# A change to a kernel

A Trainium2 kernel in raw Bass. Each change is traced through the code before it is run; then its result is given, and at the end why.

## The kernel

This version passes the check below. Parts that the changes do not touch are left out, as marked.

~~~python
from contextlib import ExitStack
import concourse.bass as bass
from concourse import mybir
P = 128
F32 = mybir.dt.float32
F32R = mybir.dt.float32r
I32 = mybir.dt.int32
U16 = mybir.dt.uint16
BF16 = mybir.dt.bfloat16
ALU = mybir.AluOpType
ACT = mybir.ActivationFunctionType
AX = mybir.AxisListType
ds = bass.ds
FAR = 1.0e30
EPS = 1.0e-5
# ... lines 16 to 21 stand in the diff
        self.const = sem("pre_const")
        self.zeros = sem("pre_zeros")
        self.rows = sem("pre_rows")
        self.rows2 = sem("pre_rows2")
        self.floats = sem("pre_floats")
        self.turned = sem("pre_turned")
        self.extremes = sem("pre_extremes")
        self.extremes_turned = sem("pre_extremes_turned")
        self.best = sem("pre_best")
        self.row = sem("pre_row")
# ... lines 32 to 40 stand in the diff
        self.chain = sem("pre_chain")
class AdjSems:
    def __init__(self, sem):
        self.self_hot = sem("adj_self_hot")
        self.hot = sem("adj_hot")
        self.mm = sem("adj_mm")
        self.evac = sem("adj_evac")
        self.turned = sem("adj_turned")
        self.copied = sem("adj_copied")
# ... lines 50 to 54 left out
        self.dinv = sem("adj_dinv")
# ... lines 56 to 59 left out
        self.root = sem("ln0_root")
        self.norm = sem("ln0_norm")
        self.act = sem("ln0_act")
        self.chain = sem("ln0_chain")
# ... lines 64 to 73 stand in the diff
        self.mm = sem("rel_mm")
        self.ybuf = sem("rel_ybuf")
        self.yout = sem("rel_yout")
# ... lines 77 to 83 stand in the diff
        self.low = sem("sum_low")
        self.mm = sem("sum_mm")
        self.yhigh = sem("sum_yhigh")
        self.ylow = sem("sum_ylow")
        self.ymm = sem("sum_ymm")
        self.ofree = sem("sum_ofree")
# ... lines 90 to 94 left out
        self.turned = sem(f"{name}_turned")
# ... lines 96 to 103 left out
class Transform:
    def __init__(self, sems, first, tiles):
        self.copied, self.turned, self.high, self.low, self.mm, self.ohigh, self.ofree = sems
        self.first, self.last = first, first + tiles
class Aggregation:
# ... lines 109 to 115 stand in the diff
            self.norm, self.act = sem(f"{name}_norm"), sem(f"{name}_act")
        if residual and normed:
            self.stat, self.root = sem(f"{name}_stat"), sem(f"{name}_root")
# ... lines 119 to 122 left out
def gnn_stack(nc, A, out):
    x, src, dst, rel = A["x"], A["src"], A["dst"], A["edge_type_34"]
    N, D = x.shape
    E = src.shape[0]
    NR = A["L1_gnn_W_rel"].shape[0]
    KB = D // P
    KG = KB // 2
    HF = D // 2
    NT = -(-N // P)
    NP = NT * P
    EC = -(-E // P)
    ECP = -(-(EC + QUAD - 1) // QUAD) * QUAD
# ... lines 135 to 141 stand in the diff
    assert D % (2 * P) == 0 and NT % 2 == 0 and NR % 2 == 0 and KB == 6 and ELAST > 0
    x_state = nc.dram_tensor("x_state", (NP, D), F32).ap()
    h_table = nc.dram_tensor("h_table", (NP, D), F32).ap()
    records = nc.dram_tensor("records", (P * RC, 2), I32).ap()
    messages = nc.dram_tensor("messages", (YROWS, D), F32).ap()
    inv_table = nc.dram_tensor("inv_table", (NP * NR, 1), F32).ap()
    with ExitStack() as ctx:
        def sb(name, shape, dt):
            return ctx.enter_context(nc.sbuf_tensor(name, shape, dt))
        def sem(name):
            return ctx.enter_context(nc.semaphore(name))
        adj = sb("adj", [P, NT, NP], U16)
        h_act = sb("h_act", [P, NT, D], F32)
        xw = sb("xw", [P, 2, NT, D], F32R)
        w_a = sb("w_a", [P, 2, KB, D], F32R)
        w_raw = sb("w_raw", [P, KB, D], F32)
        agg_w = sb("agg_w", [P, 2, NT, P], F32R)[:]
        h_t = sb("h_t", [P, 2, KB, P], F32R)
        rows = sb("rows", [P, 4, D], F32)
        bias = rows[:, 3, :]
        iota_n = sb("iota_n", [P, NP], U16)
        ident = sb("ident", [P, P], F32)
        ones = sb("ones", [P, P], F32)
        ident_bf = sb("ident_bf", [P, P], BF16)
        ones_r = sb("ones_r", [P, 2], F32R)
        consts = sb("consts", [P, 3], F32)
# ... lines 168 to 179 stand in the diff
        ctl_col = sb("ctl_col", [1, NT], I32)
        ctl_low = sb("ctl_low", [1, 1], I32)
        deg = sb("deg", [P, NT], F32)
        dinv = sb("dinv", [P, NT], F32)
        att = sb("att", [P, 2, NT], F32)
        att_two = sb("att_two", [P, 2, 1], F32)
        seg_max = sb("seg_max", [P, 2, NT], F32)
        stats = sb("stats", [P, 2, 6], F32)
# ... lines 188 to 200 stand in the diff
        raw_flat = w_raw[:].rearrange("p k d -> p (k d)")
        n_eq = NR * ECP
        run_count = h_flat[:, 0:n_eq]
        eq_rel = raw_flat[:, 0:n_eq // 2].bitcast(BF16)
        eq_tile = h_flat[:, 0:NT * ECP].rearrange("p (t j) -> p t j", t=NT)
        eq_work = h_flat[:, NT * ECP:2 * NT * ECP].rearrange("p (t j) -> p t j", t=NT)
# ... lines 207 to 217 left out
            return xtile if n in ("L2a", "L2b") else rows[:, u, :]
# ... lines 219 to 231 left out
        work_f = h_flat[:, work0 + ECP:work0 + 2 * ECP]
        col_no = h_flat[:, work0 + 2 * ECP:work0 + 3 * ECP]
        before = h_flat[:, work0 + 3 * ECP:work0 + 3 * ECP + P]
        ps = ctx.enter_context(nc.psum_tensor("ps", [P, 8, 512], F32))
# ... lines 236 to 239 left out
        def turn_group(g):
            return ps[:, turn_bank[g], 0:2 * P]
        def acc_out(u):
            return ps[:, 2 + 2 * u:4 + 2 * u, 0:HF]
        def halves(ap):
            return ap.rearrange("p (h n) -> p h n", h=2)
# ... lines 246 to 251 stand in the diff
        x_land = [sem(f"x_land{u}") for u in range(2)]
        x_copy, zeroed = sem("x_copy"), sem("zeroed")
        rec_slot = [sem(f"rec_slot{k}") for k in range(4)]
        rec_back = sem("rec_back")
        inv_store = sem("inv_store")
        turn_taken = sem("turn_taken")
        C = AdjSems(sem)
        LN = NormSems(sem)
        STAGES = ("L0a", "L0b", "L1", "L2a", "L2b", "L3")
        t_sems = [sem(f"t_{n}") for n in ("copied", "turned", "high", "low", "mm", "ohigh", "ofree")]
        g_sems = [sem(f"g_{n}") for n in ("high", "low", "mm", "ofree")]
        RESID = ("L0b", "L1", "L2b", "L3")
        T = {n: Transform(t_sems, i * NT, NT) for i, n in enumerate(STAGES)}
        G = {n: Aggregation(sem, "g" + n, g_sems, i * NT, NT, n in RESID, n != "L3", n in ("L2a", "L2b"))
             for i, n in enumerate(STAGES)}
        S = {n: ScoreSems(sem, "s" + n) for n in ("L2a", "L2b")}
        R = RelSems(sem)
        y_store = [sem(f"y_store{u}") for u in range(2)]
        Q = SumSems(sem)
        y_land = [sem(f"y_land{b}") for b in range(QUAD)]
        block = ctx.enter_context(nc.Block())
        BIAS = {"L0a": "L0_gnn_b1", "L0b": "L0_gnn_b2", "L1": "L1_gnn_b_gcn", "L2a": "L2_gnn_b1", "L2b": "L2_gnn_b2",
# ... lines 274 to 277 left out
        BH = NT // 2
# ... lines 279 to 290 left out
        def column(c0, q, q0, k, last=ECP - 1):
# ... lines 292 to 302 left out
        def _(sp):
# ... lines 304 to 314 left out
            at = E
            while at < ECP * P:
                n = min(ECP * P - at, 3 * 80)
# ... lines 318 to 324 stand in the diff
                  .then_inc(w_land[h], 16)
            def dense_weights(n, w):
# ... lines 327 to 335 stand in the diff
                    sp.wait_ge(T[n].turned, KG * T[n].last)
                    sp.dma_start(x_place(n, 0), x_state[0:P, :]).then_inc(x_land[0], 16)
                def one(t, u, more, _):
                    xtile = x_place(n, u)
                    if more or n in S:
# ... lines 341 to 365 left out
            sp.wait_ge(C.inv, NT)
            sp.dma_start(inv_table.rearrange("(t p r) a -> p t (r a)", p=P, r=NR), inv_cnt).then_inc(inv_store, 16)
            sp.wait_ge(x_copy, 16)
            sp.wait_ge(zeroed, 16 * 3)
            sp.wait_ge(C.turned, NT)
            for u in range(2):
                sp.dma_start(rows[:, 1 + u, :], x_state[u * P:(u + 1) * P, :]).then_inc(x_land[u], 16)
            with sp.Fori(1, NT // 2) as i:
                for u in range(2):
# ... lines 375 to 383 stand in the diff
            with sp.Fori(1, NR) as r:
                for h in range(2):
                    sp.wait_ge(w_low, r * 2 + (w_no["rel"] * 2 - 1 + h))
                    sp.dma_start(w_raw[:, 3 * h:3 * h + 3, :],
                                 w_rel[ds(r, 1), 3 * h * P:3 * (h + 1) * P, :].rearrange("a (k p) d -> p (a k) d", p=P))\
# ... lines 389 to 395 stand in the diff
                    for b in range(QUAD):
                        j = column(c0, q, q0, b)
                        sp.wait_ge(Q.ylow, q * QUAD + b + 1)
                        sp.dma_start(w_raw[:, b, :], messages[ds(j * P, P), :])\
                          .then_inc(y_land[b], 16)
# ... lines 401 to 407 stand in the diff
                sp.wait_ge(G[last].ofree, G[last].last + 2)
                if n == "L2a":
                    sp.wait_ge(G[last].norm, NT)
# ... lines 411 to 423 stand in the diff
        def _(pool):
            pool.memset(stage_b, -1).then_inc(pre.pads, 1)
            pool.memset(agg_f, 0.0).then_inc(pre.zeros, 1)
            pool.memset(ident[:], 0.0).then_inc(pre.const, 1)
            pool.memset(before[:], 1.0).then_inc(pre.const, 1)
            pool.memset(ones[:], 1.0).then_inc(pre.const, 1)
            pool.memset(ones_r[:].bitcast(F32), 1.0).then_inc(pre.const, 1)
            pool.memset(consts[:, 0:1], EPS).then_inc(pre.const, 1)
            pool.memset(consts[:, 1:2], FAR).then_inc(pre.const, 1)
            pool.iota(consts[:, 2:3], pattern=[[1, 1]], base=CH, channel_multiplier=RC,
                      allow_small_or_imprecise_dtypes=True).then_inc(pre.const, 1)
            pool.iota(iota_n[:], pattern=[[1, NP]], base=0, channel_multiplier=0,
                      allow_small_or_imprecise_dtypes=True).then_inc(pre.const, 1)
            pool.iota(node_of[:], pattern=[[P, NT]], base=0, channel_multiplier=1,
                      allow_small_or_imprecise_dtypes=True).then_inc(pre.const, 1)
            pool.iota(col_no, pattern=[[1, ECP]], base=0, channel_multiplier=0,
                      allow_small_or_imprecise_dtypes=True).then_inc(pre.const, 1)
            pool.iota(col_up, pattern=[[1, ECP]], base=1, channel_multiplier=0,
# ... lines 442 to 458 stand in the diff
                pool.wait_ge(rec_slot[k], 16 * turn)
                pool.sem_inc(turn_taken, 1)
                pool.tensor_copy(rec_stage[:, k, :], rec_out[:, ds(j, 1), :].rearrange("p a w -> p (a w)"))\
                    .then_inc(pre.rec_copy, 1)
                pool.wait_ge(pre.rec_copy, j + 1)
                pool.sem_inc(turn_taken, 1)
                pool.indirect_dma_start(out=records, out_offset=bass.IndirectOffsetOnAxis(rec_stage[:, k, 0:1], 0),
                                        in_=rec_stage[:, k, 1:3], in_offset=None).then_inc(rec_slot[k], 16)
            with pool.Fori(0, (EC - 1) // 4) as i:
                for k in range(4):
                    put(4 * i + k, k, i)
            for j in range((EC - 1) // 4 * 4, EC):
                put(j, j % 4, j // 4)
            for k in range(4):
# ... lines 473 to 520 stand in the diff
            def split_high(n, slot, after, count):
                act.wait_ge(after, count)
                for h in range(2):
                    act.wait_ge(w_land[h], n * 16 + 16)
                    act.activation(w_slot[slot][:, 0, 3 * h:3 * h + 3, :], w_raw[:, 3 * h:3 * h + 3, :], ACT.Copy)\
                       .then_inc(w_high, 1)
            def turn_high(s, t, busy):
                for g in range(KG):
                    act.wait_ge(s.turned, KG * t + (g + 1))
                    if busy:
                        act.wait_ge(s.mm, KG * t + (g + 1 - KG))
                    act.activation(h_t[:, 0, 2 * g:2 * g + 2, :], turn_group(g).rearrange("p (k n) -> p k n", k=2), ACT.Copy)\
                       .then_inc(s.high, 1)
            def transform(n):
                s = T[n]
                turn_high(s, s.first, False)
                def one(t, u, more, _):
# ... lines 538 to 542 left out
                    if n in S:
                        act.wait_ge(S[n].kept, t + 1)
                        act.wait_ge(S[n].best, 2 * t)
                        for k in range(2):
                            act.activation(pen[:, k, :], adj[:, ds(t, 1), k * (NP // 2):(k + 1) * (NP // 2)]
                                           .rearrange("p a n -> p (a n)"), ACT.Relu,
                                           bias=consts[:, 1:2], scale=-FAR).then_inc(S[n].pen, 1)
# ... lines 550 to 556 left out
            def agg_gcn(n):
                g = G[n]
                def high(t, busy):
# ... lines 560 to 571 left out
            def agg_gat(n, following):
                g, s = G[n], S[n]
                def weights(t, busy):
                    act.wait_ge(s.row, t + 1)
                    for k in range(2):
                        if busy:
                            act.wait_ge(g.low, 2 * t + (2 * g.first + k - 1))
                        for b in range(BH):
                            ins = act.activation(logit[k][:, b, :], score_row(t, 0), ACT.Identity,
                                                 bias=att_s[:, BH * k + b:BH * k + b + 1])
# ... lines 582 to 585 left out
                    for k in range(2):
                        act.wait_ge(s.mask, 2 * t + (k + 1))
                        if busy:
                            act.wait_ge(g.mm, 2 * t + (2 * g.first + k - 1))
                        act.activation(agg_w[:, 0, BH * k:BH * (k + 1), :], logit[k], ACT.Copy).then_inc(g.high, 1)
                act.wait_ge(s.turned, 1)
                weights(0, False)
                split_high(w_no[following], 0, T[n].mm, KG * T[n].last)
                def one(t, u, more, _):
                    if more:
                        weights(t + 1, True)
# ... lines 597 to 603 stand in the diff
                act.wait_ge(C.turned, t)
                act.activation(adj_t, ps_flat[:, 0:NP], ACT.Copy, accum_out=deg[:, ds(t, 1)]).then_inc(C.evac, 1)
                act.wait_ge(C.turned, t + 1)
                act.activation(adj[:, :, ds(t * P, P)], ps_flat[:, 3 * 512:3 * 512 + NP].rearrange("p (s d) -> p s d", d=P),
                               ACT.Copy).then_inc(C.copied, 1)
            act.wait_ge(C.evac, NT)
            act.activation(small[:, 7, 0:NT], deg[:], ACT.Sqrt).then_inc(C.root, 1)
            split_high(w_no["L0a"], 0, C.evac, NT)
            tile_pairs(act, lambda t, u, more, _: root_and_relu(LN, t, True))
            transform("L0a")
            split_high(w_no["L0b"], 0, T["L0a"].mm, KG * T["L0a"].last)
            agg_gcn("L0a")
            transform("L0b")
            split_high(w_no["rel"], 0, T["L0b"].mm, KG * T["L0b"].last)
# ... lines 618 to 635 stand in the diff
                    act.wait_ge(Q.mm, KG * t)
                    act.activation(h_t[:, 0, 2 * g:2 * g + 2, :], turn_group(g).rearrange("p (k n) -> p k n", k=2), ACT.Copy)\
                       .then_inc(Q.high, 1)
            def sum_tile(t, more):
                q0, q1, c0 = quads(act, t)
                with act.Fori(q0, q1) as q:
                    for k in range(QUAD):
                        act.wait_ge(y_land[k], q * 16 + 16)
                        act.wait_ge(Q.ymm, q * QUAD + (k + 1))
# ... lines 645 to 660 left out
            agg_gcn("L3")
        @block.vector
        def _(dve):
            done = [0]
            def link(ins):
                done[0] += 1
# ... lines 667 to 674 stand in the diff
            def turn_low(s, t):
                for g in range(KG):
                    dve.wait_ge(s.high, KG * t + (g + 1))
                    dve.tensor_tensor(h_t[:, 1, 2 * g:2 * g + 2, :], turn_group(g).rearrange("p (k n) -> p k n", k=2),
                                      h_t[:, 0, 2 * g:2 * g + 2, :].bitcast(F32), ALU.subtract).then_inc(s.low, 1)
            def transform(n):
                s = T[n]
                def copy(t, u):
                    dve.tensor_copy(rows[:, u, :], tile_rows(h_act, t)).then_inc(s.copied, 1)
# ... lines 684 to 689 left out
                def one(t, u, more, two):
# ... lines 691 to 696 left out
                    ins = dve.scalar_tensor_tensor(
                        halves(tile_rows(xw[:, 1], t)), acc_out(u), 1.0 if n in S else dinv[:, ds(t, 1)],
                        halves(tile_rows(xw[:, 0], t).bitcast(F32)), ALU.mult, ALU.subtract)
                    if n in S:
                        dve.wait_ge(S[n].kept, t + 1)
                        dve.sem_inc(turn_taken, 1)
                        for k in range(2):
                            ins = dve.tensor_tensor_reduce(halves(att_junk[k]), acc_out(u), halves(att_rows[k]),
                                                           1.0, 0.0, ALU.mult, ALU.add, att_two[:, k, :])
                    ins.then_inc(s.ofree, 1)
                    if n in S:
# ... lines 708 to 711 left out
                        for k in range(2):
                            at = slice(k * (NP // 2), (k + 1) * (NP // 2))
# ... lines 714 to 731 left out
            def finish(n, t, u):
# ... lines 733 to 739 left out
                ins = dve.scalar_tensor_tensor(halves(tile_rows(h_act, t)), acc_out(u), scale, halves(bias),
# ... lines 741 to 756 left out
            def agg_gcn(n):
                g = G[n]
                def low(t):
                    for k in range(2):
                        dve.wait_ge(g.high, 2 * t + (2 * g.first + k + 1))
                        b = slice(BH * k, BH * (k + 1))
                        dve.tensor_tensor(agg_w[:, 1, b, :], adj[:, b, ds(t * P, P)], agg_f[:, 0, b, :], ALU.subtract)\
                           .then_inc(g.low, 1)
# ... lines 765 to 771 stand in the diff
                    finish(n, t, u)
                tile_pairs(dve, one)
            def agg_gat(n, following):
                g, s = G[n], S[n]
                dve.wait_ge(s.turned, 1)
# ... lines 777 to 782 left out
                def weights(t):
# ... lines 784 to 797 left out
                    for k in range(2):
                        dve.wait_ge(g.high, 2 * t + (2 * g.first + k + 1))
                        b = slice(BH * k, BH * (k + 1))
                        dve.tensor_tensor(agg_w[:, 1, b, :], logit[k], agg_f[:, 0, b, :], ALU.subtract).then_inc(g.low, 1)
                diagonals(0)
                weights(0)
# ... lines 804 to 810 stand in the diff
                    if two:
                        dve.wait_ge(s.row, t + 2)
# ... lines 813 to 819 stand in the diff
            dve.wait_ge(pre.rows2, 96)
            dve.tensor_copy(float_b, stage_b).then_inc(pre.floats, 1)
            dve.wait_ge(pre.turned, 1)
            dve.tensor_copy(edge[:, :, 0:P], ps[:, 0, 0:3 * P].rearrange("p (a n) -> p a n", a=3))
            link(dve.tensor_copy(edge[:, :, P:ECP], ps[:, 1, 0:96].rearrange("p (a n) -> p a n", a=3)))
# ... lines 825 to 829 left out
            for k, cols in enumerate((col_up, col_down)):
                link(dve.tensor_tensor(eq_work, eq_tile, cols.unsqueeze(1).broadcast_to([P, NT, ECP]), ALU.mult))
                ins = dve.tensor_reduce(small[:, 0, NT * k:NT * (k + 1)], eq_work, AX.X, ALU.max)
# ... lines 833 to 856 left out
            upto, own, n_ch, c_end, c_beg, base = (small[:, 2 + k, 0:NR] for k in range(6))
# ... lines 858 to 861 left out
            ahead, total = ps[:, 4, 0:NR], ps[:, 4, 64:64 + NR]
# ... lines 863 to 868 left out
            link(dve.tensor_tensor(c_beg, c_end, n_ch, ALU.subtract))
            link(dve.scalar_tensor_tensor(base, c_beg, float(P), ahead, ALU.mult, ALU.add))
            link(dve.tensor_scalar(base, base, -1.0, None, ALU.add))
            link(dve.tensor_tensor(base[:, 1:NR], base[:, 1:NR], upto[:, 0:NR - 1], ALU.subtract))
            link(dve.tensor_tensor(run3, run3, base.unsqueeze(2).broadcast_to([P, NR, ECP]), ALU.add))
            link(dve.tensor_tensor(run_count, run_count, eq_rel, ALU.mult))
# ... lines 875 to 888 stand in the diff
            link(dve.tensor_copy(place_i, work_f))
            dve.tensor_scalar(lane_i, place_i, P - 1, None, ALU.bitwise_and)
            link(dve.tensor_scalar(chunk_i, place_i, 7, None, ALU.arith_shift_right))
            dve.tensor_copy(lane_f, lane_i)
            link(dve.tensor_copy(chunk_f, chunk_i))
            link(dve.scalar_tensor_tensor(lane_f, lane_f, float(RC), chunk_f, ALU.mult, ALU.add))
            link(dve.tensor_scalar(chunk_f, edge[:, 2, :], 0.0, consts[:, 2:3], ALU.is_lt, ALU.mult))
# ... lines 896 to 902 stand in the diff
                dve.wait_ge(C.turned, t)
                dve.tensor_scalar(self_hot[:, 0:NP], iota_n[:], node_of[:, ds(t, 1)], None, ALU.is_equal)\
                   .then_inc(C.self_hot, 1)
                q0, q1, c0 = quads(dve, t)
                with dve.Fori(q0, q1) as q:
                    for k in range(QUAD):
                        j = column(c0, q, q0, k)
                        o = oh[:, k % 2]
                        dve.wait_ge(C.mm, q * QUAD + (k + 1))
# ... lines 912 to 934 left out
            transform("L0a")
            split_low(w_no["L0b"], 0)
            agg_gcn("L0a")
            dve.wait_ge(G["L0a"].act, NT)
            transform("L0b")
            split_low(w_no["rel"], 0)
# ... lines 941 to 963 stand in the diff
            dve.tensor_copy(rows[:, 0, :], tile_rows(h_act, 0)).then_inc(Q.copied, 1)
            turn_low(Q, 0)
            def sum_tile(t, more):
                if more:
                    dve.wait_ge(Q.turned, KG * t + KG)
                    dve.tensor_copy(rows[:, 0, :], tile_rows(h_act, t + 1)).then_inc(Q.copied, 1)
                q0, q1, c0 = quads(dve, t)
# ... lines 971 to 1000 left out
        def _(pe):
            def turn(s, tile):
                for g in range(KG):
                    for k in (2 * g, 2 * g + 1):
                        ins = pe.transpose(turn_out(k), tile[:, k * P:(k + 1) * P], ident[:])
                    ins.then_inc(s.turned, 1)
            def products(s, t, g, w, acc, stop):
                pe.wait_ge(s.low, KG * t + (g + 1))
                for k in (2 * g, 2 * g + 1):
                    for a, b in ((0, 0), (0, 1), (1, 0)):
                        for h in range(2):
                            ins = pe.matmul(acc(h), h_t[:, a, k, :], w[:, b, k, h * HF:(h + 1) * HF],
# ... lines 1013 to 1030 left out
            def aggregate(n):
# ... lines 1032 to 1036 left out
                def rows_of_scores(t):
                    pe.wait_ge(S[n].diag, t + 1)
                    for which in range(2):
                        ins = pe.matmul(score_row(t, which), ones[:], diag[:, which * P:(which + 1) * P], start=True, stop=True)
                    ins.then_inc(S[n].row, 1)
                if gat:
                    s = S[n]
                    pe.wait_ge(s.best, 2 * NT)
                    for t in range(NT):
                        ins = pe.transpose(ps_flat[:, t * P:(t + 1) * P], low_best[:, t * P:(t + 1) * P], ident[:])
                    ins.then_inc(s.turned, 1)
                    rows_of_scores(0)
                def one(t, u, more, _):
                    if gat and more:
                        rows_of_scores(t + 1)
                    for k in range(2):
# ... lines 1053 to 1055 left out
                        def block_products(b, parts):
                            for a, c in parts:
                                first, last = b == 0 and a == 0 and c == 0, b == NT - 1 and (gat and a == 1 or not gat and c == 1)
                                for h in range(2):
                                    ins = pe.matmul(ps[:, 2 + 2 * u + h, 0:HF], agg_w[:, a, b, :],
                                                    xw[:, c, b, h * HF:(h + 1) * HF], start=first, stop=last,
                                                    skip_group_check=True)
                                if gat and c == 0:
                                    ins = pe.matmul(ps[:, 2 + 2 * u, HF:HF + 2], agg_w[:, a, b, :], ones_r[:],
# ... lines 1065 to 1067 left out
                        if gat:
                            for b in blocks:
                                ins = block_products(b, ((0, 0), (0, 1), (1, 0)))
                        else:
                            block_products(blocks[0], ((0, 0), (0, 1)))
                            with pe.If(low_parts > 0):
                                for b in blocks:
                                    block_products(b, ((1, 0),))
                            for b in blocks[1:]:
# ... lines 1077 to 1083 stand in the diff
                ins = pe.transpose(ps[:, 1, a * 32:(a + 1) * 32], float_b[:, a, :], ident[0:32, 0:32])
            ins.then_inc(pre.turned, 1)
            pe.wait_ge(pre.extremes, 1)
            pe.transpose(ps[0:2 * NT, 2, 0:P], small[:, 0, 0:2 * NT], ident[:]).then_inc(pre.extremes_turned, 1)
            pe.wait_ge(pre.best, 1)
            pe.matmul(ps[0:1, 3, 0:2 * NT], small[0:2 * NT, 1, 0:1], ident[0:2 * NT, 0:2 * NT], start=True, stop=True)\
# ... lines 1090 to 1097 left out
            with pe.Fori(0, NT) as t:
# ... lines 1099 to 1105 left out
                with pe.Fori(q0, q1) as q:
                    for k in range(QUAD):
                        pe.wait_ge(C.hot, q * QUAD + (k + 1))
                        for lo, hi in cuts:
                            ins = pe.matmul(ps_flat[:, lo:hi], oh[:, k % 2, 0:P], oh[:, k % 2, P + lo:P + hi],
# ... lines 1111 to 1114 left out
                for b in range(NT):
                    ins = pe.transpose(ps_flat[:, 3 * 512 + b * P:3 * 512 + (b + 1) * P], adj_t[:, b * P:(b + 1) * P], ident[:])
# ... lines 1117 to 1128 left out
            with pe.Fori(0, NR // 2) as i:
                for u in range(2):
# ... lines 1131 to 1133 left out
                    c0, c1 = bounds(pe, ctl_rel, r, CH)
# ... lines 1135 to 1149 left out
            def sum_tile(t, more):
# ... lines 1151 to 1159 left out
                with pe.Fori(q0, q1) as q:
                    for k in range(QUAD):
                        pe.wait_ge(Q.ylow, q * QUAD + (k + 1 + QUAD))
                        for b in range(2):
                            for h in range(2):
                                ins = pe.matmul(rel_acc(t)(h), agg_w[:, 0, k, :], y_part[:, b, k, h * HF:(h + 1) * HF],
# ... lines 1166 to 1191 left out
~~~

## The check

Each version is built for the chip and then run in the instruction-level simulator with its race detector on. The run must end, and the outputs must be finite and agree with the reference within bounds. A version can fail by a data race, a semaphore race, a deadlock, NaN or inf, wrong values, a read of memory that it has not written, or a refusal by the build. The simulator fills memory that was never written with NaN and refuses most reads of bytes that still belong to an earlier tile.

## Change 1, to the kernel above

~~~diff
--- before.py
+++ after.py
@@ -16,6 +16,7 @@
 SLOPE = 0.2
 HIGH_EXACT = 4096
 QUAD = 4
+RING = 4
 class EdgeSems:
     def __init__(self, sem):
         self.pads = sem("pre_pads")
@@ -32,9 +33,7 @@
         self.tot = sem("pre_tot")
         self.prefix = sem("pre_prefix")
         self.tile_ctl = sem("pre_tile_ctl")
-        self.rel_ctl = sem("pre_rel_ctl")
         self.eq_done = sem("pre_eq_done")
-        self.filled = sem("pre_filled")
         self.recs = sem("pre_recs")
         self.rec_ready = sem("pre_rec_ready")
         self.rec_copy = sem("pre_rec_copy")
@@ -64,10 +63,11 @@
 class RelSems:
     def __init__(self, sem):
         self.addr = sem("rel_addr")
-        self.got = sem("rel_got")
+        self.got = [sem(f"rel_got{k}") for k in range(RING)]
+        self.ready = sem("rel_ready")
         self.wgot = sem("rel_wgot")
-        self.wkept = sem("rel_wkept")
         self.copied = sem("rel_copied")
+        self.whigh = sem("rel_whigh")
         self.turned = sem("rel_turned")
         self.high = sem("rel_high")
         self.low = sem("rel_low")
@@ -77,7 +77,6 @@
         self.stored = sem("rel_stored")
 class SumSems:
     def __init__(self, sem):
-        self.bias = sem("sum_bias")
         self.copied = sem("sum_copied")
         self.turned = sem("sum_turned")
         self.high = sem("sum_high")
@@ -109,7 +108,6 @@
     def __init__(self, sem, name, sems, first, tiles, residual, normed, attention):
         self.high, self.low, self.mm, self.ofree = sems
         self.first, self.last = first, first + tiles
-        self.bias = sem(f"{name}_bias")
         if residual:
             self.xin, self.xadd, self.xout = sem(f"{name}_xin"), sem(f"{name}_xadd"), sem(f"{name}_xout")
         if normed:
@@ -135,7 +133,7 @@
     EFULL = E // P
     ELAST = E - EFULL * P
     CH = NR + (E - 1) // P
-    CH += CH % 2
+    CH = -(-CH // RING) * RING
     RC = CH + 1
     YROWS = ECP * P + P
     LASTROWS = N - (NT - 1) * P
@@ -168,12 +166,12 @@
         node_of = sb("node_of", [P, NT], F32)
         edge = sb("edge", [P, 3, ECP], F32)
         rec_out = sb("rec_out", [P, ECP, 3], I32)
-        rec_in = sb("rec_in", [P, RC + 2, 2], I32)
+        rec_in = sb("rec_in", [P, RC + RING, 2], I32)
         rec_stage = sb("rec_stage", [P, 4, 3], I32)
         at_flat = rec_stage[:].rearrange("p a w -> p (a w)")
-        gather_at, w_at, scatter_at = at_flat[:, 0:1], at_flat[:, 1:2], at_flat[:, 2:4]
-        w_got = at_flat[:, 4:5].bitcast(F32)
-        w_index = sb("w_index", [P, RC + 2], I32)
+        gather_at, scatter_at = at_flat[:, 0:RING], at_flat[:, RING:2 * RING]
+        w_index = sb("w_index", [P, ECP], I32)
+        w_edge = rec_out[:].rearrange("p a w -> p (a w)")[:, 0:ECP].bitcast(F32)
         ctl_rel = sb("ctl_rel", [1, NR + 2], I32)
         ctl_half = sb("ctl_half", [1, 2], I32)
         ctl_quad = sb("ctl_quad", [1, NT + 1], I32)
@@ -188,13 +186,14 @@
         mv = sb("mv", [P, 5], F32)
         att_s, att_d = att[:, 0, :], att[:, 1, :]
         agg_f = agg_w.bitcast(F32)
-        w_edge = w_index[:].bitcast(F32)
         n_small = NR + 6
         small = bias[:, 0:8 * n_small].rearrange("p (a n) -> p a n", a=8)
         smalli = bias[:, 8 * n_small:10 * n_small].bitcast(I32).rearrange("p (a n) -> p a n", a=2)
         inv_cnt = bias[:, 10 * n_small:10 * n_small + NT * NR].rearrange("p (t r) -> p t r", t=NT)
         w_b = xw[:].rearrange("p a t d -> p (a t d)")[:, 0:2 * KB * D].rearrange("p (a k d) -> p a k d", a=2, k=KB)
         w_slot = [w_a[:], w_b]
+        xw_tail = xw[:].rearrange("p a t d -> p (a t d)")[:, 2 * KB * D:]
+        x_ring = xw_tail[:, 0:RING * D].bitcast(F32).rearrange("p (a d) -> p a d", a=RING)
         y_part = xw[:, :, 0:QUAD, :]
         h_flat = h_act[:].rearrange("p t d -> p (t d)")
         rows_flat = rows[:].rearrange("p a d -> p (a d)")
@@ -246,6 +245,8 @@
         LIST = ["L0a", "L0b"] + ["rel"] * NR + ["root", "L1", "L2a", "L2b", "L3"]
         w_no = {n: LIST.index(n) for n in ("L0a", "L0b", "rel", "root", "L1", "L2a", "L2b", "L3")}
         w_land = [sem(f"w_land{h}") for h in range(2)]
+        bias_land = sem("bias_land")
+        BIAS_ORDER = ("L0a", "L0b", "sum", "L1", "L2a", "L2b", "L3")
         w_high = sem("w_high")
         w_low = sem("w_low")
         pre = EdgeSems(sem)
@@ -318,7 +319,7 @@
                 sp.dma_start(messages[at:at + n, :].rearrange("(p r) d -> p r d", r=3), zero_rows[0:n // 3, :, :])\
                   .then_inc(zeroed, 16)
                 at += n
-            sp.wait_ge(pre.filled, 1)
+            sp.wait_ge(pre.const, 17)
             sp.dma_start(records.rearrange("(p c) w -> p c w", p=P), rec_in[:, 0:RC, :]).then_inc(pre.recs, 16)
             def half_weights(h, w):
                 sp.dma_start(w_raw[:, 3 * h:3 * h + 3, :], w[3 * h * P:3 * (h + 1) * P, :].rearrange("(k p) d -> p k d", p=P))\
@@ -327,9 +328,9 @@
                 for h in range(2):
                     sp.wait_ge(w_low, 2 * n - 1 + h)
                     half_weights(h, w)
-            def bias_row(name, signal, after, count):
+            def bias_row(name, after, count):
                 sp.wait_ge(after, count)
-                sp.dma_start(bias, A[name].rearrange("(a d) -> a d", a=1).broadcast_to([P, D])).then_inc(signal, 16)
+                sp.dma_start(bias, A[name].rearrange("(a d) -> a d", a=1).broadcast_to([P, D])).then_inc(bias_land, 16)
             def residual_tiles(n):
                 g = G[n]
                 if n not in S:
@@ -375,9 +376,9 @@
                     sp.wait_ge(LN.norm, 2 * i + (u - 1))
                     sp.dma_start(rows[:, 1 + u, :], x_state[ds(i * (2 * P) + u * P, P), :]).then_inc(x_land[u], 16)
             sp.wait_ge(inv_store, 16)
-            bias_row(BIAS["L0a"], G["L0a"].bias, C.dinv, 1)
+            bias_row(BIAS["L0a"], C.dinv, 1)
             dense_weights(w_no["L0b"], A[DENSE["L0b"]])
-            bias_row(BIAS["L0b"], G["L0b"].bias, G["L0a"].ofree, G["L0a"].last + 2)
+            bias_row(BIAS["L0b"], G["L0a"].ofree, G["L0a"].last + 2)
             w_rel = A["L1_gnn_W_rel"]
             dense_weights(w_no["rel"], w_rel[0])
             residual_tiles("L0b")
@@ -389,7 +390,7 @@
                       .then_inc(w_land[h], 16)
             dense_weights(w_no["root"], A[DENSE["root"]])
             sp.wait_ge(w_low, 2 * (w_no["root"] + 1))
-            bias_row("L1_gnn_b_rgcn", Q.bias, R.stored, 1)
+            bias_row("L1_gnn_b_rgcn", R.stored, 1)
             with sp.Fori(0, NT) as t:
                 q0, q1, c0 = quads(sp, t)
                 with sp.Fori(q0, q1) as q:
@@ -401,7 +402,7 @@
             sp.wait_ge(Q.ofree, NT + 2)
             for h in range(2):
                 half_weights(h, A[DENSE["L1"]])
-            bias_row(BIAS["L1"], G["L1"].bias, Q.ofree, NT + 2)
+            bias_row(BIAS["L1"], Q.ofree, NT + 2)
             dense_weights(w_no["L2a"], A[DENSE["L2a"]])
             residual_tiles("L1")
             for n, last, nxt in (("L2a", "L1", "L2b"), ("L2b", "L2a", "L3")):
@@ -411,13 +412,13 @@
                 for k, part in enumerate(("src", "dst")):
                     a = A[f"L2_gnn_att_{part}{1 if n == 'L2a' else 2}"]
                     sp.dma_start(att_rows[k], a.rearrange("(a d) -> a d", a=1).broadcast_to([P, D])).then_inc(S[n].att_row, 16)
-                bias_row(BIAS[n], G[n].bias, T[n].ofree, T[n].last + 2)
+                bias_row(BIAS[n], T[n].ofree, T[n].last + 2)
                 sp.wait_ge(S[n].turned, 1)
                 dense_weights(w_no[nxt], A[DENSE[nxt]])
                 if n == "L2b":
                     sp.wait_ge(S[n].best, 2 * NT)
                     residual_tiles(n)
-            bias_row(BIAS["L3"], G["L3"].bias, G["L2b"].ofree, G["L2b"].last + 2)
+            bias_row(BIAS["L3"], G["L2b"].ofree, G["L2b"].last + 2)
             sp.wait_ge(G["L2b"].norm, NT)
             residual_tiles("L3")
         @block.gpsimd
@@ -442,17 +443,14 @@
                       allow_small_or_imprecise_dtypes=True).then_inc(pre.const, 1)
             pool.iota(col_down, pattern=[[-1, ECP]], base=ECP, channel_multiplier=0,
                       allow_small_or_imprecise_dtypes=True).then_inc(pre.const, 1)
-            pool.memset(w_index[:], 0).then_inc(pre.const, 1)
-            pool.wait_ge(pre.const, 13)
+            pool.wait_ge(pre.const, 12)
             pool.affine_select(out=ident[:], in_=ident[:], compare_op=ALU.not_equal, fill=1.0, base=0,
                                pattern=[[-1, P]], channel_multiplier=1).then_inc(pre.const, 1)
             pool.affine_select(out=before[:], in_=before[:], compare_op=ALU.is_gt, fill=0.0, base=0,
                                pattern=[[1, P]], channel_multiplier=-1).then_inc(pre.const, 1)
             pool.memset(rec_in[:, :, 0:1], 0).then_inc(pre.const, 1)
-            pool.iota(rec_in[:, :, 1:2], pattern=[[0, RC + 2], [1, 1]], base=ECP * P, channel_multiplier=1).then_inc(pre.const, 1)
+            pool.iota(rec_in[:, :, 1:2], pattern=[[0, RC + RING], [1, 1]], base=ECP * P, channel_multiplier=1).then_inc(pre.const, 1)
             pool.iota(rec_out[:, :, 2:3], pattern=[[P, ECP], [1, 1]], base=0, channel_multiplier=1).then_inc(pre.const, 1)
-            pool.wait_ge(pre.const, 18)
-            pool.sem_inc(pre.filled, 1)
             pool.wait_ge(pre.recs, 16)
             pool.wait_ge(pre.rec_ready, 1)
             def put(j, k, turn):
@@ -473,48 +471,50 @@
                 pool.wait_ge(rec_slot[k], 16 * len(range(k, EC, 4)))
             pool.dma_start(rec_in[:, 0:RC, :], records.rearrange("(p c) w -> p c w", p=P)).then_inc(rec_back, 16)
             pool.wait_ge(inv_store, 16)
+            pool.memset(w_edge[:, EC:ECP], 0.0).then_inc(R.addr, 1)
+            for j in range(EC):
+                pool.indirect_dma_start(out=w_edge[:, j:j + 1], out_offset=None, in_=inv_table,
+                                        in_offset=bass.IndirectOffsetOnAxis(w_index[:, j:j + 1], 0)).then_inc(R.wgot, 16)
             pool.wait_ge(rec_back, 16)
             pool.wait_ge(G["L0b"].table, 16 * NT)
             pool.wait_ge(G["L0b"].xout, 16 * NT)
-            def gather(c, copied):
-                pool.tensor_copy(gather_at, rec_in[:, ds(c, 1), 0:1].rearrange("p a w -> p (a w)")).then_inc(R.addr, 1)
-                pool.tensor_copy(w_at, w_index[:, ds(c, 1)]).then_inc(R.addr, 1)
-                pool.wait_ge(R.addr, copied)
+            def gather(c, k, copies):
+                pool.tensor_copy(gather_at[:, k:k + 1], rec_in[:, ds(c, 1), 0:1].rearrange("p a w -> p (a w)"))\
+                    .then_inc(R.addr, 1)
+                pool.wait_ge(R.addr, copies)
                 pool.sem_inc(turn_taken, 1)
-                pool.indirect_dma_start(out=rows[:, 1, :], out_offset=None, in_=h_table,
-                                        in_offset=bass.IndirectOffsetOnAxis(gather_at, 0)).then_inc(R.got, 16)
-                pool.indirect_dma_start(out=w_got, out_offset=None, in_=inv_table,
-                                        in_offset=bass.IndirectOffsetOnAxis(w_at, 0)).then_inc(R.wgot, 16)
-            def keep(c):
-                pool.wait_ge(R.wgot, c * 16 + 16)
-                pool.sem_inc(turn_taken, 1)
-                pool.tensor_copy(w_edge[:, ds(c, 1)], w_got).then_inc(R.wkept, 1)
-                pool.wait_ge(R.wkept, c + 1)
-                pool.sem_inc(turn_taken, 1)
-                pool.wait_ge(R.copied, c + 1)
-                pool.sem_inc(turn_taken, 1)
-            gather(0, 2)
-            keep(0)
-            gather(1, 4)
-            pairs = pool.value_load(ctl_half[0:1, 0:1], min_val=1, max_val=CH // 2)
-            with pool.Fori(0, pairs) as i:
-                for u in range(2):
-                    c = 2 * i + u
-                    keep(c + 1)
-                    gather(c + 2, 3 * c + 6)
-                    pool.wait_ge(y_store[u], 16 * i)
+                pool.indirect_dma_start(out=x_ring[:, k, :], out_offset=None, in_=h_table,
+                                        in_offset=bass.IndirectOffsetOnAxis(gather_at[:, k:k + 1], 0)).then_inc(R.got[k], 16)
+            for c in range(RING - 1):
+                gather(c, c, c + 2)
+            for c in range(RING - 2):
+                pool.wait_ge(R.got[c], 16)
+                pool.sem_inc(R.ready, 1)
+            fours = pool.value_load(ctl_half[0:1, 0:1], min_val=1, max_val=CH // RING)
+            with pool.Fori(0, fours) as i:
+                for k in range(RING):
+                    c = RING * i + k
+                    u, ahead, near = k % 2, (k + RING - 1) % RING, (k + RING - 2) % RING
+                    pool.wait_ge(R.copied, c)
+                    pool.sem_inc(turn_taken, 1)
+                    gather(c + (RING - 1), ahead, 2 * c + (RING + 1))
+                    pool.wait_ge(R.got[near], 16 * i + (16 if k < 2 else 32))
+                    pool.sem_inc(R.ready, 1)
+                    pool.wait_ge(y_store[u], 32 * i + 16 * (k // 2))
                     pool.sem_inc(R.ybuf, 1)
-                    pool.tensor_copy(scatter_at[:, u:u + 1], rec_in[:, ds(c, 1), 1:2].rearrange("p a w -> p (a w)"))\
+                    pool.tensor_copy(scatter_at[:, k:k + 1], rec_in[:, ds(c, 1), 1:2].rearrange("p a w -> p (a w)"))\
                         .then_inc(R.addr, 1)
-                    pool.wait_ge(R.addr, 3 * c + 7)
+                    pool.wait_ge(R.addr, 2 * c + (RING + 2))
                     pool.sem_inc(turn_taken, 1)
                     pool.wait_ge(R.yout, c + 3)
                     pool.sem_inc(turn_taken, 1)
-                    pool.indirect_dma_start(out=messages, out_offset=bass.IndirectOffsetOnAxis(scatter_at[:, u:u + 1], 0),
+                    pool.indirect_dma_start(out=messages, out_offset=bass.IndirectOffsetOnAxis(scatter_at[:, k:k + 1], 0),
                                             in_=rows[:, 2 + u, :], in_offset=None).then_inc(y_store[u], 16)
-            for s, n, more in ((y_store[0], 16, 0), (y_store[1], 16, 0), (R.got, 32, 32), (R.wgot, 32, 32)):
-                pool.wait_ge(s, pairs * n + more)
+            for sm, n, more in ((y_store[0], 32, 0), (y_store[1], 32, 0), (R.got[0], 16, 16), (R.got[1], 16, 16),
+                                (R.got[2], 16, 16), (R.got[3], 16, 0)):
+                pool.wait_ge(sm, fours * n + more)
                 pool.sem_inc(turn_taken, 1)
+            pool.wait_ge(R.wgot, 16 * EC)
             pool.sem_inc(R.stored, 1)
         @block.scalar
         def _(act):
@@ -597,7 +597,7 @@
                     root_and_relu(g, t, n in RESID)
                 tile_pairs(act, one)
             act.wait_ge(pre.tile_ctl, 2)
-            act.wait_ge(pre.const, 18)
+            act.wait_ge(pre.const, 17)
             with act.Fori(0, NT) as t:
                 q1 = act.value_load(ctl_quad[0:1, ds(t + 1, 1)], min_val=0, max_val=QMAX)
                 act.wait_ge(C.mm, q1 * QUAD + 2)
@@ -618,18 +618,35 @@
             agg_gcn("L0b")
             act.sem_inc(R.yout, 2)
             act.wait_ge(G["L0b"].mm, 2 * G["L0b"].last)
+            def rel_split(r, slot, first):
+                for p in range(first, first + 2):
+                    act.wait_ge(w_land[p // 3], r * 16 + (w_no["rel"] * 16 + 16))
+                    act.activation(w_slot[slot][:, 0, p, :], w_raw[:, p, :], ACT.Copy).then_inc(R.whigh, 1)
+            def rel_out(c):
+                act.wait_ge(R.mm, c * KG + KG)
+                act.wait_ge(R.ybuf, c + 1)
+                act.activation(rows[:, ds(c % 2 + 2, 1), :].rearrange("p a (h n) -> p (a h) n", h=2),
+                               ps[:, ds(c % 2 * 2 + 2, 2), 0:HF], ACT.Copy).then_inc(R.yout, 1)
+            def rel_high(c, g):
+                act.wait_ge(R.turned, KG * c + (g + 1))
+                act.wait_ge(R.mm, KG * c + (g + 1 - KG))
+                act.activation(h_t[:, 0, 2 * g:2 * g + 2, :], turn_group(g).rearrange("p (k n) -> p k n", k=2), ACT.Copy)\
+                   .then_inc(R.high, 1)
             turn_high(R, 0, False)
             with act.Fori(0, NR // 2) as i:
                 for u in range(2):
                     r = 2 * i + u
                     c0, c1 = bounds(act, ctl_rel, r, CH)
-                    split_high(r + (w_no["rel"] + 1), 1 - u, R.mm, c0 * KG)
-                    with act.Fori(c0, c1) as c:
-                        turn_high(R, c + 1, True)
-                        act.wait_ge(R.mm, c * KG + KG)
-                        act.wait_ge(R.ybuf, c + 1)
-                        act.activation(rows[:, ds(c % 2 + 2, 1), :].rearrange("p a (h n) -> p (a h) n", h=2),
-                                       ps[:, ds(c % 2 * 2 + 2, 2), 0:HF], ACT.Copy).then_inc(R.yout, 1)
+                    for g in range(KG):
+                        rel_high(c0 + 1, g)
+                        if g < KG - 1:
+                            rel_split(r + 1, 1 - u, 2 * g)
+                    rel_out(c0)
+                    rel_split(r + 1, 1 - u, 4)
+                    with act.Fori(c0 + 1, c1) as c:
+                        for g in range(KG):
+                            rel_high(c + 1, g)
+                        rel_out(c)
             def root_high(t):
                 for g in range(KG):
                     act.wait_ge(Q.turned, KG * t + (g + 1))
@@ -667,8 +684,9 @@
                 ins.then_inc(pre.chain, 1)
                 dve.wait_ge(pre.chain, done[0])
             def split_low(n, slot):
+                at = n if n <= w_no["rel"] else n - NR
                 for h in range(2):
-                    dve.wait_ge(w_high, n * 2 + (h + 1))
+                    dve.wait_ge(w_high, at * 2 + (h + 1))
                     w = w_slot[slot]
                     dve.tensor_tensor(w[:, 1, 3 * h:3 * h + 3, :], w_raw[:, 3 * h:3 * h + 3, :],
                                       w[:, 0, 3 * h:3 * h + 3, :].bitcast(F32), ALU.subtract).then_inc(w_low, 1)
@@ -765,7 +783,7 @@
                 low(0)
                 if n == STAGES[0]:
                     dve.sem_inc(g.ofree, 2)
-                dve.wait_ge(g.bias, 16)
+                dve.wait_ge(bias_land, 16 * (BIAS_ORDER.index(n) + 1))
                 def one(t, u, more, _):
                     if more:
                         low(t + 1)
@@ -804,7 +822,7 @@
                 dve.wait_ge(s.row, 1)
                 diagonals(1)
                 split_low(w_no[following], 0)
-                dve.wait_ge(g.bias, 16)
+                dve.wait_ge(bias_land, 16 * (BIAS_ORDER.index(n) + 1))
                 def one(t, u, more, two):
                     if more:
                         weights(t + 1)
@@ -813,7 +831,7 @@
                         diagonals(t + 2)
                     finish(n, t, u)
                 tile_pairs(dve, one)
-            dve.wait_ge(pre.const, 18)
+            dve.wait_ge(pre.const, 17)
             dve.tensor_copy(ident_bf[:], ident[:]).then_inc(pre.floats, 1)
             dve.wait_ge(pre.rows, 48)
             dve.tensor_copy(float_a, stage_a).then_inc(pre.floats, 1)
@@ -875,14 +893,13 @@
             dve.sem_inc(pre.eq_done, 1)
             link(dve.tensor_reduce(work_f, run_count.rearrange("p (r j) -> p j r", j=ECP), AX.X, ALU.add))
             half_i, half_f = smalli[0:1, 1, 0:1], small[0:1, 1, 1:2]
-            link(dve.tensor_scalar(half_f, c_end[0:1, NR - 1:NR], 1.0, None, ALU.add))
+            link(dve.tensor_scalar(half_f, c_end[0:1, NR - 1:NR], float(RING - 1), None, ALU.add))
             link(dve.tensor_copy(half_i, half_f))
-            link(dve.tensor_scalar(ctl_half[0:1, 0:1], half_i, 1, None, ALU.arith_shift_right))
+            link(dve.tensor_scalar(ctl_half[0:1, 0:1], half_i, 2, None, ALU.arith_shift_right))
             link(dve.tensor_copy(half_f, ctl_half[0:1, 0:1]))
             dve.memset(ctl_rel[0:1, 0:1], 0)
             dve.tensor_copy(ctl_rel[0:1, 1:NR], c_end[0:1, 0:NR - 1])
-            dve.tensor_scalar(ctl_rel[0:1, NR:NR + 1], half_f, 2.0, None, ALU.mult).then_inc(pre.rel_ctl, 1)
-            dve.wait_ge(pre.rel_ctl, 1)
+            link(dve.tensor_scalar(ctl_rel[0:1, NR:NR + 1], half_f, float(RING), None, ALU.mult))
             lane_i, lane_f = work_i, h_flat[:, 0:ECP]
             chunk_i, chunk_f = h_flat[:, ECP:2 * ECP].bitcast(I32), h_flat[:, 2 * ECP:3 * ECP]
             place_i = h_flat[:, 3 * ECP:4 * ECP].bitcast(I32)
@@ -896,7 +913,7 @@
             dve.tensor_tensor(rec_out[:, :, 0], lane_f, chunk_f, ALU.add)
             dve.tensor_scalar(rec_out[:, :, 1], edge[:, 0, :], 0.0, None, ALU.max)
             link(dve.scalar_tensor_tensor(work_f, edge[:, 1, :], float(NR), edge[:, 2, :], ALU.mult, ALU.add))
-            dve.tensor_scalar(w_index[:, 0:ECP], work_f, 0.0, None, ALU.max).then_inc(pre.rec_ready, 1)
+            dve.tensor_scalar(w_index[:], work_f, 0.0, None, ALU.max).then_inc(pre.rec_ready, 1)
             dve.wait_ge(pre.rec_ready, 1)
             link(dve.memset(self_hot[:, NP:NP + NR], 0.0))
             with dve.Fori(0, NT) as t:
@@ -941,23 +958,40 @@
             agg_gcn("L0b")
             def copy_rows(c):
                 dve.wait_ge(R.turned, KG * c)
-                dve.wait_ge(R.got, 16 * c + 16)
-                dve.tensor_copy(rows[:, 0, :], rows[:, 1, :]).then_inc(R.copied, 1)
-            dve.wait_ge(R.got, 16)
-            dve.tensor_copy(rows[:, 0, :], rows[:, 1, :]).then_inc(R.copied, 1)
+                dve.wait_ge(R.ready, c + 1)
+                dve.tensor_copy(rows[:, 0, :], x_ring[:, ds(c % RING, 1), :].rearrange("p a d -> p (a d)")).then_inc(R.copied, 1)
+            def rel_low(c, g):
+                dve.wait_ge(R.high, KG * c + (g + 1))
+                dve.tensor_tensor(h_t[:, 1, 2 * g:2 * g + 2, :], turn_group(g).rearrange("p (k n) -> p k n", k=2),
+                                  h_t[:, 0, 2 * g:2 * g + 2, :].bitcast(F32), ALU.subtract).then_inc(R.low, 1)
+            def rel_split(r, slot, first):
+                w = w_slot[slot]
+                for p in range(first, first + 2):
+                    dve.wait_ge(R.whigh, r * KB + (p + 1 - KB))
+                    ins = dve.tensor_tensor(w[:, 1, p, :], w_raw[:, p, :], w[:, 0, p, :].bitcast(F32), ALU.subtract)
+                    if p % 3 == 2:
+                        ins.then_inc(w_low, 1)
+            dve.wait_ge(R.ready, 1)
+            dve.tensor_copy(rows[:, 0, :], x_ring[:, 0, :]).then_inc(R.copied, 1)
             turn_low(R, 0)
             copy_rows(1)
             with dve.Fori(0, NR // 2) as i:
                 for u in range(2):
                     r = 2 * i + u
                     c0, c1 = bounds(dve, ctl_rel, r, CH)
-                    split_low(r + (w_no["rel"] + 1), 1 - u)
-                    with dve.Fori(c0, c1) as c:
-                        turn_low(R, c + 1)
+                    for g in range(KG):
+                        rel_low(c0 + 1, g)
+                        if g < KG - 1:
+                            rel_split(r + 1, 1 - u, 2 * g)
+                    copy_rows(c0 + 2)
+                    rel_split(r + 1, 1 - u, 4)
+                    with dve.Fori(c0 + 1, c1) as c:
+                        for g in range(KG):
+                            rel_low(c + 1, g)
                         copy_rows(c + 2)
             chunks = dve.value_load(ctl_rel[0:1, NR:NR + 1], min_val=1, max_val=CH)
             dve.wait_ge(R.copied, chunks + 2)
-            dve.wait_ge(Q.bias, 16)
+            dve.wait_ge(bias_land, 16 * (BIAS_ORDER.index("sum") + 1))
             dve.wait_ge(G["L0b"].act, NT)
             dve.sem_inc(Q.ofree, 2)
             dve.sem_inc(Q.ylow, QUAD)
@@ -1077,7 +1111,7 @@
                                 ins = block_products(b, ((0, 0), (0, 1)))
                         ins.then_inc(g.mm, 1)
                 tile_pairs(pe, one)
-            pe.wait_ge(pre.const, 18)
+            pe.wait_ge(pre.const, 17)
             pe.wait_ge(pre.floats, 3)
             for a in range(3):
                 pe.transpose(ps[:, 0, a * P:(a + 1) * P], float_a[:, a, :], ident[:])
~~~

### Trace

1. The hunks in order:
- `RING = 4` is added. `rel_ctl`, `filled`, `wkept`, `Q.bias` and the per-stage `bias` semaphores go. `R.got[4]`, `R.ready`, `R.whigh` and `bias_land` come.
- `CH` is rounded up to 4.
- `rec_in` grows to `RC + RING` columns. `w_index` becomes `[P, ECP]`. `w_edge` moves into `rec_out`. `gather_at` and `scatter_at` become 4 columns each of `rec_stage`.
- `x_ring` is laid over `xw` after `w_b`.
- SP: the `pre.filled` wait becomes a `pre.const` wait for 17, and the bias loads share `bias_land`.
- Pool: one memset goes, the weight gathers move earlier, and the chunk loop is unrolled by 4.
- Act and DVE: weight splitting is woven into each relation's first chunk, which is peeled. `split_low` gets a shifted count.
- DVE: chunk-count arithmetic, and copies from the ring.

2. `pre.const`. Printed increments before the pool's own wait: six memsets (ident, before, ones, ones_r, two consts) and six iotas (consts, iota_n, node_of, col_no, col_up, col_down), which is 12. Two affine_selects, one memset and two iotas follow, giving 17. Every changed wait is 12 or 17. SP's wait for 17 covers both `rec_in` fills. Closed.

3. `rel_ctl` is replaced by `link`, which increments `pre.chain` and waits for `done[0]`. The `ctl_rel` memset and copy precede it on the same engine, whose queue is strict FIFO in the Trainium skill's PSUM page.

4. Chunk counts. With c_end = 5: 5 + 3 = 8, shifted by 2 gives 2, so `ctl_rel[NR]` is 8. With c_end = 8: 11 >> 2 = 2, again 8. The maximum stays within `CH // RING` because `CH` is a multiple of 4. The highest gather column is 4F + 2 <= CH + 2, while `rec_in` has CH + 5 columns. Columns from RC on keep the 0 of the memset, a valid row of `h_table`. Closed.

5. `w_edge` over `rec_out`: can a put still read it? Each `put` waits `pre.rec_copy >= j + 1` before its DMA, so all copies out of `rec_out` are finished. The memset covers columns EC to ECP-1, at least three since ECP >= EC + 3. The gathers cover 0 to EC-1. `w_index` is fully written by DVE before `pre.rec_ready`, which the pool waited for, and `inv_store >= 16` precedes the gathers. The order was by edge column before too: `w_at` was copied from `w_index[:, c]` and the result kept at `w_edge[:, c]`. The largest column the sum can name is `ECP-1` by `column`'s default `last`. The readers come after `R.stored`, which follows `R.wgot >= 16*EC`, through SP's bias row and `bias_land >= 48`. That wait takes the full total, so sharing one semaphore among flying DMAs is harmless, in line with the Trainium skill's DMA page on full counts.

6. `R.addr`. The memset makes 1 and the initial gathers 2, 3, 4, against waits c + 2 = 2, 3, 4. In trip c the gather copy gives 4 + 2c + 1 = 2c + 5 and the scatter copy 2c + 6, matching `2*c + (RING+1)` and `2*c + (RING+2)`.

7. Ring slots. Trip c gathers chunk c+3 into slot (k+3)%4, which held c-1. `R.copied >= c` says that chunks 0 to c-1 were copied.
- c = 0 fills slot 3, never used.
- c = 1 fills slot 0 after chunk 0's copy.
- The middle trip c = 6 (i = 1, k = 2) fills slot 1 with chunk 9 after chunk 5's copy. It then waits `got[0] >= 16 + 32 = 48` for chunk 8, that slot's third use.
- k = 0, i = 1: chunk 6 in slot 2 is the second use, wait 32. Correct.

The address column being overwritten belonged to chunk c-1, whose landing was waited for at trip c-3 or before the loop. Each `got[k]` has one DMA in flight.

8. Ready counts. There are two before the loop and one per trip, so trip c makes c + 3, meaning chunks 0 to c+2 have landed. The last `copy_rows(4F + 1)` wants 4F + 2, and 2 + 4F are given. Final waits: slots 0, 1 and 2 have F + 1 uses, slot 3 has F, as coded.

9. Stores. Trip c = 4i + k has 2i + k//2 earlier stores on its parity, which is the wait `32*i + 16*(k//2)`. The scatter column of c-4 is free by then. The final wait is 32F each. Closed.

10. Does `x_ring` hit live data? It lies at 12D to 16D of `xw`; `w_b` is 0 to 12D. The first gather waits for `G["L0b"].table` and `xout` at 16*NT, which follow every tile's result and hence all of L0b's reads of `xw`. In the sum, `y_part[1]` starts at NT*D and would overlap only for NT above 8. SP loads the messages after `R.stored`, and each load waits for `Q.ylow`, whose first QUAD comes from DVE after its last ring copy. That is ordered in either case. The size needs NT >= 8; N is not printed. D = 768 and NT = 8 fit, with the ring ending exactly at 16D.

11. Act's weave. In relation r, `rel_high(c0+1, 0)` waits for `R.mm >= 3*c0 + 1`. This exceeds the old 3*c0, so relation r-1's products from slot 1-u are finished before `rel_split` writes there. DVE writes the low half only after `R.whigh`. Argument r+1 gives (r+1)*6 + p + 1 - 6 = 6r + p + 1, equal to Act's count after piece p. `w_land` wants (r+1)*16 + rel*16 + 16, the load of LIST entry rel + r + 1. For r = NR-1 that is root.

12. `w_low` rises at p = 2 and p = 5, two per relation, as SP expects. The unsignalled pieces before each one are older on the same FIFO engine. SP's overwrite of `w_raw` is thereby behind both the DVE and the Act reads.

13. `w_high` now lacks NR pairs. L1 is entry NR + 3, so `at = 3` and the waits are 7 and 8. L0a, L0b and rel gave 6, and L1's own two make 8. Root never goes through `split_low`. Closed.

14. Can the weave lock? DVE runs low 0, pieces 0-1, low 1, pieces 2-3, low 2, `copy_rows(c0+2)`, pieces 4-5. Act runs the matching highs, then `rel_out(c0)` before pieces 4-5. `rel_out` needs `R.mm` of chunk c0, whose lows were made one chunk earlier, and `ybuf >= c0 + 1` from pool trip c0. That trip first needs `yout >= c0 + 2`, chunk c0-1's output, already given. The ready count c0 + 3 is given in the same trip before its `yout` wait. The loads for r+1 need only relation r's `w_low`. No cycle appears; PE's chunk body is left out but unchanged.

15. Peeling: what of an empty relation? With c0 = c1 the peeled chunk would still run. The lines that form `n_ch` are left out. `CH = NR + (E-1)//P` also bounds counts with at least one chunk per relation. Both ends of `Fori(c0+1, c1)` are registers as before, and `copy_rows(c0+2)` is already in the peel.

16. `bias_land`. SP's issue order is L0a, L0b, sum, L1, L2a, L2b, L3, the same as `BIAS_ORDER`. Each later load waits on something DVE signals after passing the previous bias wait: `G["L0a"].ofree`, then `R.stored` through L0b's outputs, `Q.ofree`, `T["L2a"].ofree` and so on. No two loads are in flight together, so no wait can be met by another load's increments.

17. Weighing. No count, slot or overlay failed. The riskiest new access is the gather into `x_ring[:, ahead, :]`; `pool.wait_ge(R.copied, c)` closes it against DVE's reads, and the `table` wait closes it against L0b's. Residual risk lies in empty relations, empty loops and NT, none visible. The forecast is a pass.

Verdict before the run: it passes the check (chance of passing: 83 in 100).

### Result

The version failed with a data race.

~~~text
RaceCondition: Single-core race (core 0)
WRITE(messages) without proper synchronization with prior op WRITE(messages) that updates y_store1 to 1360, but this WRITE only waited on y_store1 >= 1344. Both are SDMA packets (numbered per (queue, engine) ring, over the whole run, in the order their producers registered them): prior is packet #657 on SWDGE queue 0 (qPoolDynamic) engine 8; current is packet #659 on SWDGE queue 0 (qPoolDynamic) engine 8: same ring (engine 8), but no packet from #657 up to (not including) #659 carries DMB or WB, and a bit on the later packet itself orders nothing before it. Remedy: DMB or WB on the earlier pac [cut]
Prior Instruction I-1268 :  PL DMACopy out=[dt.float32@messages_set:[[768, 20608], [1, 768]]] in=[dt.float32@rows_set+2304:[[3072, 128], [1, 768]], dt.int32@rec_stage_set+5:[[12, 128], [1, 1]], R[Pool_last_index_1266]] queue=qPoolDynamic mode=Copy oob_is_err=True cce_op=AluOpType.bypass single_packet=False ant_dge_precooked=False  update:S[y_store1]+=16
Current Instruction I-1314 :  PL DMACopy out=[dt.float32@messages_set:[[768, 20608], [1, 768]]] in=[dt.float32@rows_set+1536:[[3072, 128], [1, 768]], dt.int32@rec_stage_set+6:[[12, 128], [1, 1]], R[Pool_last_index_1312]] queue=qPoolDynamic mode=Copy oob_is_err=True cce_op=AluOpType.bypass single_packet=False ant_dge_precooked=False  update:S[y_store0]+=16
~~~

## Trying a fix

The prior write is the scatter of `k = 1`: `rec_stage_set+5`, `y_store1` to 1360, its 85th store, so i = 42 and c = 169. The current one, `rec_stage_set+6`, is c = 170; it knows only `y_store1 >= 1344`, store c-2's wait in the trip before. Unfilled lanes all carry row `ECP * P + p`, so two neighbouring chunks with the same lane unfilled write one row. The change rounds the chunk count up to fours, not twos, which likely adds wholly unfilled chunks 170 and 171 after the last used one. Step 9 checked one parity only. This repair orders store c-1 before store c, by a completed count on the other parity's semaphore; same-ring order is insufficient. Waiting there keeps ring and rounding, and also covers relation boundaries without enlarging `messages`.

~~~diff
--- before.py
+++ after.py
@@ -506,4 +506,6 @@
                         .then_inc(R.addr, 1)
                     pool.wait_ge(R.addr, 2 * c + (RING + 2))
+                    pool.sem_inc(turn_taken, 1)
+                    pool.wait_ge(y_store[1 - u], 32 * i + 16 * ((k + 1) // 2))
                     pool.sem_inc(turn_taken, 1)
                     pool.wait_ge(R.yout, c + 3)
~~~

Before trip 4i + k, the other parity has 2i + (k+1)//2 stores: 2i, 2i+1, 2i+1, 2i+2. The wait counts exactly those, so i = 42, k = 2 asks for 1360. Every awaited store is already issued, so no cycle arises, and no space changes. The remaining risk is a fault in the later sum or layers, which this message could hide; the counts recounted in the trace hold, so a pass is likely. Chance of passing: 84 in 100.

The patched version passed the check.

The run confirms that joining store c to store c-1 closes the race; the patched version was not run on a chip. The count of 1344 is the 84 odd stores up to chunk 167, which the trip of chunk 169 had waited for; seen from chunk 170 that is store c-3, not c-2. How many chunks are spare stays unproven. The wait cures the fault but orders more than needed: it holds back neighbours with distinct rows too, so the overlap of stores of opposite parity is given up. The iota's fill could be mended instead, with separate dump rows for odd and even columns and a larger `YROWS`.

## Why change 1 failed

The rule comes from the message, and the Trainium skill's DMA page agrees: a shared ring does not order two writes. A wait for the first one's full count does, and the message also names a DMB or WB bit on the earlier packet.

No wait protected these lines before the change either, since stores were counted per parity there too. The old rounding to twos gave at most one spare chunk, so two wholly spare chunks never met. The pair in the message is more likely the last used chunk, 169, partly filled, beside the wholly spare 170; with an even count of used chunks the old rounding added no spare chunk. A partly spare chunk beside another with the same lane spare was kept out, if at all, by how the edges fill the chunks.

On a chip the order would not matter to the result: SP loads `messages[ds(j * P, P), :]` with j at most ECP-1, so dump rows are never read. This was not run on a chip.

The trace in hindsight. Step 9 closed the stores on same-parity counts and address columns: "Trip c = 4i + k has 2i + k//2 earlier stores on its parity". It never asked whether neighbouring trips of opposite parity share a destination row. Step 4 followed the rounding, yet examined only record field 0: "Columns from RC on keep the 0 of the memset, a valid row of `h_table`". Field 1, the scatter row, went unchecked.

The printed code sufficed to see it. `[0, RC + RING]` repeats the same rows in every column, and adding `float(RING - 1)` before the shift by 2 permits up to three spare chunks. Step 4's own example, c_end = 5 giving 8, contains spare chunks 5, 6 and 7, with no wait between stores 5 and 6 before the patched version.

Step 15 asked about too few chunks, never surplus ones. Step 17's "No count, slot or overlay failed" left DRAM destination rows out.

To carry over. When a change rounds a scatter loop up further, compute the destination rows of the padding iterations and of the unfilled lanes beside them, and check that any two sharing a row are joined by a completion wait; counts kept per parity do not order neighbours.
